# A change to a kernel

A Trainium2 kernel in raw Bass. Each change is traced through the code before it is run; then its result is given, and at the end why.

## The inputs

From the reference program:

~~~python
kernel_name = 'mk_decoder_preln_d1_seqx_r8_d90bc3'
~~~

The reference program's inputs, by name, type and shape:

~~~text
x: float32 [64, 64, 128]
ctx_1024: float32 [64, 64, 128]
L0_attn_W_DQ: float32 [128, 32]
L0_attn_b_DQ: float32 [32]
L0_attn_W_UQ: float32 [32, 1024]
L0_attn_b_UQ: float32 [1024]
L0_attn_W_DKV: float32 [128, 32]
L0_attn_b_DKV: float32 [32]
L0_attn_W_UK: float32 [32, 1024]
L0_attn_b_UK: float32 [1024]
L0_attn_W_UV: float32 [32, 1024]
L0_attn_b_UV: float32 [1024]
L0_attn_W_QR: float32 [32, 256]
L0_attn_b_QR: float32 [256]
L0_attn_W_KR: float32 [128, 32]
L0_attn_b_KR: float32 [32]
L0_attn_W_O: float32 [1024, 128]
L0_attn_b_O: float32 [128]
L0_xattn_Wg: float32 [128, 8]
L0_xattn_bg: float32 [8]
L0_xattn_W1: float32 [8, 128, 512]
L0_xattn_b1: float32 [8, 512]
L0_xattn_W2: float32 [8, 512, 128]
L0_xattn_b2: float32 [8, 128]
L0_ffn_gate_w: float32 [32, 128]
L0_ffn_gate_bias: float32 [32]
L0_ffn_w_gate: float32 [32, 64, 128]
L0_ffn_w_up: float32 [32, 64, 128]
L0_ffn_w_down: float32 [32, 128, 64]
L0_ffn_sh_gate: float32 [128, 128]
L0_ffn_sh_up: float32 [128, 128]
L0_ffn_sh_down: float32 [128, 128]
~~~

## The kernel

This version passes the check below. Parts that the changes do not touch are left out, as marked.

~~~python
import math
from contextlib import ExitStack
import concourse.bass as bass
from concourse import mybir
F32 = mybir.dt.float32
F32R = mybir.dt.float32r
U32 = mybir.dt.uint32
I32 = mybir.dt.int32
ALU = mybir.AluOpType
ACT = mybir.ActivationFunctionType
AX = mybir.AxisListType
ds = bass.ds
P = 128
T, D = 4096, 128
NT = T // P
ST = 512
NS = T // ST
TPS = ST // P
S = 64
SPT = P // S
H, DK, DC, DR = 8, 128, 32, 32
QR = DC + 1
KV = DC + DR
HP = H // 2
KR = S + QR
E1, F1 = 8, 512
FB = F1 // P
NC1 = E1 * FB
NBK = (2 * T + E1 * (ST - 1)) // ST
NCB = NBK * FB
E2, I2 = 32, 64
NP2 = E2 // 2
NC2 = NP2 + 1
GR, GE, TOPG = 8, 4, 4
NG = NC2 // 4 * 3 + 1
NP = 6
FB2 = (0, 1, 4, 5)
SCALE2 = 2.5
EPS = 1e-5
# ... lines 40 to 46 stand in the diff
NV = NT - 3
NQ = 4
CTX = dict(turn=(-6, -4, -3, -2), copy=(-4, -3, -2, -1), product=(-3, -2, -1, 0), read=(-2, -1, 0, 1), back=(1, 2))
PARTS = ((0, 4), (4, 8), (8, 16), (16, 32))
def head_steps(n, names):
    return [(name, (n - offset) // TPS, part) for name in names for offset, part in HEAD[name]
            if (n - offset) % TPS == 0 and 0 <= (n - offset) // TPS < NS]
# ... lines 54 to 67 stand in the diff
    steps = [(name, 1) for name, s in FIRST.items() if divmod(s, NC2) == (i, p)]
    return steps + [(name, j) for name, s in SLOTS.items() if name not in ("accS", "tp", "x2")
                    for j in [i + 1 if s >= 0 else i + 2] if s % NC2 == p and 2 <= j < NS]
def weighted_at():
    steps, done = {}, 0
    for n in range(NS * NC2):
        left = NS * NC2 - 1 - n
# ... lines 75 to 80 stand in the diff
    for n, some in weighted_at().items():
        here = [m for m in some if m % NC2 in HALVES and 1 <= m // NC2 < NS - 1]
        steps[n + SPLIT] = [(m, k + i) for i, m in enumerate(here)]
        k += len(here)
    return steps
class Chain:
    def __init__(self, eng, sem, per=0):
        self.eng, self.sem, self.per, self.base, self.k = eng, sem, per, 0, 0
    def round(self, j):
        self.base, self.k = j * self.per, 0
    def done(self, ins):
        self.k += 1
        ins.then_inc(self.sem, 1)
        self.eng.wait_ge(self.sem, self.base + self.k)
    def end(self):
        assert self.k == self.per, (self.k, self.per)
def decoder_kernel(nc, x, ctx_in, W_DQ, b_DQ, W_UQ, b_UQ, W_DKV, b_DKV, W_UK, b_UK, W_UV, b_UV, W_QR, b_QR,
                   W_KR, b_KR, W_O, b_O, Wg, bg, W1, b1, W2, b2, gate_w, gate_bias, w_gate, w_up, w_down,
                   sh_gate, sh_up, sh_down, out):
    def tiles(ap):
        return ap.rearrange("b s d -> (b s) d").rearrange("(t p) d -> p t d", p=P)
    def row(ap):
        return ap.rearrange("(o n) -> o n", o=1)
    def col(ap):
        return ap.rearrange("(n o) -> n o", o=1)
    x_v, out_v, ctx_v = tiles(x), tiles(out), tiles(ctx_in)
    xs = nc.dram_tensor("x_sorted", (NBK * ST, D), F32, kind="Internal").ap()
    ys = nc.dram_tensor("y_sorted", (NBK * ST, D), F32, kind="Internal").ap()
    cs = nc.dram_tensor("c_rows", (NS, E2, ST), F32, kind="Internal").ap()
    xs_v, ys_v = (z.rearrange("(b p t) d -> b p t d", p=P, t=TPS) for z in (xs, ys))
    with ExitStack() as stack:
        def allocator(st):
            return lambda name, shape, dt=F32: st.enter_context(nc.sbuf_tensor(name, shape, dt))
        sb = allocator(stack)
        bank = [stack.enter_context(nc.psum_tensor(f"bank{i}", [P, 512], F32)) for i in range(4)]
        score_banks = stack.enter_context(nc.psum_tensor("score_banks", [P, 2, 512], F32))
        bank += [score_banks[:, i, :] for i in range(2)]
        pair_banks = stack.enter_context(nc.psum_tensor("pair_banks", [P, 2, 512], F32))
        bank += [pair_banks[:, i, :] for i in range(2)]
        x_all = sb("x_all", [P, NT, D])
        bT = sb("bT", [P, E1, FB + 1])
        gwT = sb("gwT", [P, E2])
        gbias = sb("gbias", [P, E2])
        ident = sb("ident", [P, P])
        before = sb("before", [P, GR, GR])
        mhalf = sb("mhalf", [P, NT])
        meps = sb("meps", [P, TPS])
        spare = sb("spare", [P, 1])
        one = sb("one", [P, 1])
        warm = sb("warm", [P, 1])
        mv1 = sb("mv1", [P, NT, 2])
        nm1 = sb("nm1", [P, NT])
        wts = sb("wts", [P, NT, 2])
        posi = sb("posi", [P, NT, 2], U32)
        ebi = sb("ebi", [P, NBK], I32)
        wraw = sb("wraw", [P, WB, 2, F1])
        bcur = sb("bcur", [P, BB, FB + 1])
        with ExitStack() as outer:
# ... lines 139 to 166 left out
            ctxb = a("ctxb", [P, NS, TPS, P])
# ... lines 168 to 209 left out
        with ExitStack() as st:
            a = allocator(st)
            Gh, Gl = (a(n, [P, NC2, P], F32R) for n in ("Gh", "Gl"))
            Uh, Ul = (a(n, [P, NC2, P], F32R) for n in ("Uh", "Ul"))
            Dn = a("Dn", [P, NC2, P])
            Dh, Dl = (a(n, [P, len(HALVES), P], F32R) for n in ("Dh", "Dl"))
            t_h, t_l = (a(n, [P, HB2, ST], F32R) for n in ("t_h", "t_l"))
            yg = a("yg", [P, 2, TPS, 2, D])
            fxh, fxl = (a(n, [P, 2 * ST], F32R) for n in ("fxh", "fxl"))
            cT = a("cT", [P, P])
            lgS = a("lgS", [P, P])
            cw = a("cw", [P, TPS, E2])
            r_s = a("r_s", [P, RB2, ST])
            rc_s = a("rc_s", [P, CB2, ST])
            t_s = a("t_s", [P, TB2, ST])
            accS = a("accS", [P, ST])
# ... lines 226 to 270 left out
        A = {n: sem("at_" + n) for n in (
            "xn xo xT xh xl kv_ps kvs kvh kv cq_ps cq k_ps kst v_ps vh s_ps max sm exp sum rden p pv pT_ps ph "
            "u_ps uh o_ps x1 bst mva eps rstd xs").split()}
        B = {n: sem("f1_" + n) for n in (
            "xT_ps xh xl up r hl dn yT yt_ps ysb w1h w1l w2h w2l").split()}
        F = {n: sem("f2_" + n) for n in (
            "up gate act rc t th tl dn accS tp x2 cmb1 cmb bst pstat prstd pnb pxn pxT_ps fxh xT fxl lg lgS back sc cw c_ps cT "
# ... lines 278 to 283 left out
        def f2_dst(g):
# ... lines 285 to 288 left out
            return [(hi[:, NP2:NC2, :], lo[:, NP2:NC2, :] if lo is not None else None, slice(n, n + 1))
# ... lines 290 to 298 left out
        def _(sp):
# ... lines 300 to 318 left out
            for i in range(4, NS):
# ... lines 320 to 374 left out
            def store_out(i):
                sp.wait_ge(F["x2"], i + 1)
                sp.dma_start(out_v[:, i * TPS:(i + 1) * TPS, :], x_all[:, i * TPS:(i + 1) * TPS, :]).then_inc(s_out, 16)
            def spread_c(j):
                sp.wait_ge(F["cT"], j + 1)
                for t in range(TPS):
                    sp.dma_start(cs[j][:, t * P:(t + 1) * P], cT[t * E2:(t + 1) * E2, :]).then_inc(s_cs, 16)
                sp.wait_ge(s_cs, 16 * TPS * (j + 1))
                rows = cs[j].rearrange("(k q) t -> q k t", q=2)
                for g in range(NBG):
                    at = slice(g * BG, (g + 1) * BG)
                    if j >= 1:
                        sp.wait_ge(F["t"], (j - 1) * NC2 + g * BG + 12)
# ... lines 388 to 394 left out
            for j in range(1, NS):
# ... lines 396 to 398 left out
            store_out(NS - 2)
            store_out(NS - 1)
            sp.wait_ge(s_out, 16 * NS)
        @block.gpsimd
        def _(pool):
# ... lines 404 to 433 left out
            pool.memset(one[:, :], 1.0)
            pool.memset(vf[:, :, :, :, :], 0.0).then_inc(s_zeros, 1)
            pool.memset(wraw[:, WB - 1, 0, :], 0.0).then_inc(s_zeros, 1)
            pool.iota(rev[:, :], pattern=[[-1, E1]], base=E1, channel_multiplier=0,
                      allow_small_or_imprecise_dtypes=True).then_inc(s_consts, 1)
            ch.done(pool.memset(before[:, :, :], 1.0))
            pool.affine_select(out=before[:, :, :], in_=before[:, :, :], compare_op=ALU.is_gt, fill=0.0,
                               base=0, pattern=[[1, GR], [-1, GR]], channel_multiplier=0).then_inc(s_consts, 1)
            pool.iota(thr[:, :], pattern=[[ST, E1]], base=0, channel_multiplier=0,
                      allow_small_or_imprecise_dtypes=True).then_inc(s_consts, 1)
            pool.iota(blk[:, :], pattern=[[1, NBK]], base=0, channel_multiplier=0,
                      allow_small_or_imprecise_dtypes=True).then_inc(s_consts, 1)
            pool.memset(onesM[:, :], 1.0).then_inc(s_consts, 1)
            ch.done(pool.memset(tri[:, :], 1.0))
            pool.affine_select(out=tri[:, :], in_=tri[:, :], compare_op=ALU.is_gt, fill=0.0, base=0,
                               pattern=[[1, P]], channel_multiplier=-1).then_inc(s_consts, 1)
            def normalise_p(n):
                pool.wait_ge(A["rden"], n + 1)
                at = sm[:, n % NP, :].rearrange("p (h t) -> p h t", h=H)
                pool.tensor_tensor(at, at, rden[:, n % NP, :, :].to_broadcast([P, H, S]), ALU.mult)\
                    .then_inc(A["p"], 1)
            def rstd_pair(m):
                pool.wait_ge(A["eps"], m // 2 + 1)
                at = mva[:, (m - 1) % 8:(m - 1) % 8 + 2, 1]
                pool.tensor_tensor(at, at, mhalf[:, 0:2], ALU.pow).then_inc(A["rstd"], 1)
            def scatter(m):
                pool.wait_ge(A["xs"], m + 1)
                if m == 0:
                    pool.wait_ge(s_pos, 1)
                    pool.wait_ge(s_zero, 16)
                for c in range(2):
                    pool.indirect_dma_start(out=xs, out_offset=bass.IndirectOffsetOnAxis(ap=posi[:, m, c:c + 1], axis=0),
                                            in_=xsb[:, m % SC, :], in_offset=None).then_inc(s_sc[m % SC], 16)
            def router1_positions():
                pool.wait_ge(s_cnt, 1)
                pool.wait_ge(s_base, 1)
                ch.done(pool.tensor_tensor(pa[:, :, :], pa[:, :, :], nbase[:, :].unsqueeze(2).to_broadcast([P, E1, NT]),
                                           ALU.add))
                for c, chosen in enumerate((pick, pick2)):
                    ch.done(pool.tensor_tensor(chosen[:, :, :], pa[:, :, :].rearrange("p e t -> p t e"),
                                               chosen[:, :, :], ALU.mult))
                    ch.done(pool.tensor_tensor(fold[:, :, :], chosen[:, :, 0:4], chosen[:, :, 4:8], ALU.add))
                    ch.done(pool.tensor_tensor(fold[:, :, 0:2], fold[:, :, 0:2], fold[:, :, 2:4], ALU.add))
                    ch.done(pool.tensor_tensor(posf[:, :, c:c + 1], fold[:, :, 0:1], fold[:, :, 1:2], ALU.add))
                pool.tensor_copy(posi[:, :, :], posf[:, :, :]).then_inc(s_pos, 1)
            def add_out_bias(m):
                pool.wait_ge(A["xn"], m + 1)
                xr = x_all[:, m * TPS:(m + 1) * TPS, :]
                pool.tensor_tensor(xr, xr, obb[:, :].unsqueeze(1).to_broadcast([P, TPS, D]), ALU.add).then_inc(A["xo"], 1)
            rstd1(3)
            for n in range(NT + TAIL):
                m = n - LAG["norm"]
                if 0 <= m < NV:
                    normalise_p(m)
                if n == 4:
                    pool.wait_ge(s_N, 2)
                if 4 <= n < 4 + PB:
# ... lines 491 to 502 stand in the diff
                if part == 0 and b >= 2:
                    pool.wait_ge(B["up"], FB * (b - 1))
                if part == 1 and b >= 2:
                    pool.wait_ge(B["dn"], FB * (b - 1))
                pool.tensor_scalar((W1h, W2h)[part][:, b % 2, :], wraw[:, b % WB, part, :], 1.0, 0.0, ALU.mult,
                                   ALU.add).then_inc(B[("w1h", "w2h")[part]], 1)
            def w2_low(b):
                pool.wait_ge(B["w2h"], b + 1)
                pool.tensor_tensor(W2l[:, b % 2, :], wraw[:, b % WB, 1, :], W2h[:, b % 2, :].bitcast(F32),
                                   ALU.subtract).then_inc(B["w2l"], 1)
            def w1_low(b):
                pool.wait_ge(B["w1h"], b + 1)
                pool.tensor_tensor(W1l[:, b % 2, :], wraw[:, b % WB, 0, :], W1h[:, b % 2, :].bitcast(F32),
                                   ALU.subtract).then_inc(B["w1l"], 1)
            for b in range(2):
                w_high(b, 0)
                w1_low(b)
                w_high(b, 1)
                w2_low(b)
            for b in range(2, NBK):
                w_high(b, 0)
                w1_low(b)
                w_high(b, 1)
                w2_low(b)
            pool.wait_ge(s_y[0], 16 * ((NBK + 1) // 2))
            pool.wait_ge(s_y[1], 16 * (NBK // 2))
            def gather(j, t):
                if j >= 2 and t == 0:
                    pool.wait_ge(F["cmb"], TPS + 2 * (j - 2))
                for c in range(2):
                    pool.indirect_dma_start(
                        out=yg[:, j % 2, t, c, :], out_offset=None, in_=ys,
                        in_offset=bass.IndirectOffsetOnAxis(ap=posi[:, j * TPS + t, c:c + 1], axis=0))\
                        .then_inc(s_yg0[t] if j == 0 else s_yg[j % 2][t // 2], 16)
            def rstd(j):
                pool.wait_ge(F["pstat"], j + 1)
                pool.tensor_tensor(mvp[:, :, 1], mvp[:, :, 1], meps[:, :], ALU.add).then_inc(F["prstd"], 1)
                pool.wait_ge(F["prstd"], 2 * j + 1)
                pool.tensor_tensor(mvp[:, :, 1], mvp[:, :, 1], mhalf[:, 0:TPS], ALU.pow).then_inc(F["prstd"], 1)
            def combine(j, h):
                pool.wait_ge(s_yg[j % 2][h], 64 * ((j + 1) // 2))
                t = slice(j * TPS + 2 * h, j * TPS + 2 * h + 2)
                for c in range(2):
                    for u in (2 * h, 2 * h + 1):
                        ch.done(pool.tensor_scalar(yg[:, j % 2, u, c, :], yg[:, j % 2, u, c, :],
                                                   wts[:, j * TPS + u, c:c + 1], 0.0, ALU.mult, ALU.add))
                    ins = pool.tensor_tensor(x_all[:, t, :], x_all[:, t, :], yg[:, j % 2, 2 * h:2 * h + 2, c, :], ALU.add)
                    if c == 0:
                        ch.done(ins)
                ins.then_inc(F["cmb"], 1)
            for t in range(TPS):
                gather(0, t)
            gather(1, 0)
            rstd(0)
            for t in range(1, TPS):
                gather(1, t)
            for h in range(2):
                combine(1, h)
            rstd(1)
            for i in range(NS):
                for p in range(NC2):
                    for name, j in steps_at(i, p):
                        if name == "prstd":
                            rstd(j)
                    if i + 2 < NS and p % 2 == 0 and p < 8:
                        gather(i + 2, p // 2)
                    if i + 2 < NS and p in (8, 9):
                        combine(i + 2, p - 8)
        @block.scalar
        def _(act):
# ... lines 573 to 663 left out
            def exponent(n):
                act.wait_ge(A["sm"], n + 1)
                at = sm[:, n % NP, :]
                act.activation(at, at, ACT.Exp, scale=SM_SCALE).then_inc(A["exp"], 1)
# ... lines 668 to 677 left out
            for n in range(-LEAD, NT + TAIL):
# ... lines 679 to 690 left out
                if 0 <= n - LAG["u"] < NT:
                    values(n - LAG["u"])
                if 0 <= n - LAG["pT"] < NT:
                    transposed_p(n - LAG["pT"])
                if 0 <= n - LAG["exp"] < NT:
                    exponent(n - LAG["exp"])
# ... lines 697 to 746 left out
            def prep_c(j):
                act.wait_ge(F["c_ps"], j + 1)
                if j >= 1:
                    act.wait_ge(s_cs, 16 * TPS * j)
                copy(cT[:, :], bank[7][:, 0:P]).then_inc(F["cT"], 1)
            def acc_out(j):
                act.wait_ge(F["dn"], (j + 1) * NC2)
                if j >= 1:
                    act.wait_ge(F["tp"], j)
                copy(accS[:, :], bank[6][:, :]).then_inc(F["accS"], 1)
# ... lines 757 to 766 left out
            def silu(n):
                act.wait_ge(F["gate"], n + 1)
                if n >= RB2:
                    act.wait_ge(F["rc"], n - RB2 + 1)
                act.activation(r_s[:, n % RB2, :], bank[n % 3][:, :], ACT.Silu).then_inc(F["act"], 1)
            halved = halved_at()
            def high_t(m, k):
                act.wait_ge(F["t"], m + 1)
                if k >= HB2:
                    act.wait_ge(F["dn"], halves[k - HB2] + 1)
                copy(t_h[:, k % HB2, :], t_s[:, m % TB2, :]).then_inc(F["th"], 1)
            halves = [m for some in halved.values() for m, _ in some]
# ... lines 779 to 781 left out
            for i in range(NS):
                for p in range(NC2):
                    n = i * NC2 + p
                    if i >= 1 and p == SLOTS["accS"]:
                        acc_out(i - 1)
                    for name, j in steps_at(i, p):
# ... lines 788 to 795 left out
                        if name == "cT":
# ... lines 797 to 801 left out
            acc_out(NS - 1)
        @block.vector
        def _(dve):
# ... lines 805 to 956 left out
            def scaled(m):
                dve.wait_ge(A["rstd"], m // 2 + 1)
                if m >= SC:
                    dve.wait_ge(s_sc[m % SC], 32 * (m // SC))
                ts(xsb[:, m % SC, :], x_all[:, m, :], mva[:, m % 8, 0:1], mva[:, m % 8, 1:2],
                   ALU.subtract, ALU.mult).then_inc(A["xs"], 1)
            def summed(n):
                b = n % NP
                dve.wait_ge(A["exp"], n + 1)
                dve.tensor_reduce(ssum[:, b, :, :], sm[:, b, :].rearrange("p (h t) -> p h t", h=H), AX.X, ALU.add)\
                    .then_inc(A["sum"], 1)
            def maximum(n):
                b = n % NP
                banked = score_banks[:, :, 0:HP * S].rearrange("p j (k t) -> p j k t", k=HP)
                top = smax[:, b, :, :].rearrange("p (j k) o -> p j k o", j=2)
                dve.wait_ge(A["s_ps"], n + 1)
                dve.tensor_reduce(top, banked, AX.X, ALU.max).then_inc(A["max"], 1)
                dve.wait_ge(A["max"], n + 1)
                if n >= NP:
                    dve.wait_ge(A["pT_ps"], n - NP + 1)
                tt(sm[:, b, :].rearrange("p (j k t) -> p j k t", j=2, k=HP), banked, top.to_broadcast([P, 2, HP, S]),
                   ALU.subtract).then_inc(A["sm"], 1)
            for n in range(-LEAD, NT + TAIL):
                if n == -8:
                    keys_low()
                    negated_mean1(2)
                o, u, m = n - LAG["out"], n - LAG["sum"], n - LAG["xs"]
                if n == 6:
                    router1_counts()
                if 0 <= o < NT:
                    residual1(o)
                if 0 <= u < NT:
                    summed(u)
                if 0 <= o < NT:
                    dve.wait_ge(A["x1"], o + 1)
                    dve.bn_stats(st6a[:, o % 2, :], x_all[:, o, :]).then_inc(A["bst"], 1)
                if 0 <= u < NT:
                    dve.wait_ge(A["sum"], u + 1)
                    dve.reciprocal(rden[:, u % NP, :, :], ssum[:, u % NP, :, :]).then_inc(A["rden"], 1)
                    if u >= NV:
                        dve.wait_ge(A["rden"], u + 1)
                        at = sm[:, u % NP, :].rearrange("p (h t) -> p h t", h=H)
                        tt(at, at, rden[:, u % NP, :, :].to_broadcast([P, H, S]), ALU.mult).then_inc(A["pv"], 1)
                if 0 <= o < NT:
                    dve.wait_ge(A["bst"], o + 1)
                    dve.bn_aggr(mva[:, o % 8, :], st6a[:, o % 2, :]).then_inc(A["mva"], 1)
                    if o % 2 == 1:
                        dve.wait_ge(A["mva"], o + 1)
                        at = mva[:, (o - 1) % 8:(o - 1) % 8 + 2, 1]
                        ts(at, at, EPS, None, ALU.add).then_inc(A["eps"], 1)
                if 0 <= n < NT:
                    maximum(n)
                for name, j, part in head_steps(n, ("xl", "kvlo")):
                    if name != "kvlo" or j != 2:
                        head(name, j, part)
                if n == 3:
                    head("kvlo", 2, 0)
                if n in CTX["copy"]:
                    context(CTX["copy"].index(n))
                statistics_rest(n)
# ... lines 1017 to 1024 stand in the diff
            def y_out(b):
                dve.wait_ge(B["dn"], FB * (b + 1))
                if b >= 2:
                    dve.wait_ge(B["yt_ps"], b - 1)
                ts(yT[:, b % 2, :], bank[2 + b % 2][:, :], bcur[:, b % BB, FB:FB + 1], None, ALU.add).then_inc(B["yT"], 1)
            sorted_low(0)
            for n in range(NCB + LAG1 + 1):
                b, c = n // FB, n % FB
                if c == 0 and 0 <= b - 2 < NBK:
                    y_out(b - 2)
                if n >= NCB:
                    continue
                if c == 2 and b + 1 < NBK:
                    sorted_low(b + 1)
                dve.wait_ge(B["r"], n + 1)
                tt(h1l[:, n % NB1, :], gate_bank1(n)[:, :], h1h[:, n % NB1, :].bitcast(F32), ALU.subtract)\
                    .then_inc(B["hl"], 1)
            for g in range(NG):
                dve.wait_ge(s_f2ps, g + 1)
                if g // 4 == 2:
                    if g in (9, 10):
                        at = slice((g - 9) * 4, (g - 8) * 4)
                        dve.wait_ge(s_f2h, g)
                        tt(Dl[:, at, :], f2_bank(g), Dh[:, at, :].bitcast(F32), ALU.subtract)
                    for hi, lo, part in f2_dst(g):
                        ins = dve.tensor_copy(hi, f2_bank(g)[:, part, :])
                else:
                    dve.wait_ge(s_f2h, g + 1 if g < 8 else 11)
                    for hi, lo, part in f2_dst(g):
                        if lo is not None:
                            ins = tt(lo, f2_bank(g)[:, part, :], hi.bitcast(F32), ALU.subtract)
                ins.then_inc(s_f2l, 1)
            pc = Chain(dve, F["chain"])
            def row_statistics(j, h):
                dve.wait_ge(F["cmb"], TPS + 2 * (j - 1) + h + 1)
                for t in (2 * h, 2 * h + 1):
                    ins = dve.bn_stats(st6p[:, t, :], x_all[:, j * TPS + t, :])
                ins.then_inc(F["bst"], 1)
            def aggregate(j):
                dve.wait_ge(F["bst"], TPS + 2 * j)
                dve.wait_ge(F["pxn"], j)
                for t in range(TPS):
                    ins = dve.bn_aggr(mvp[:, t, :], st6p[:, t, :])
                ins.then_inc(F["pstat"], 1)
            def negated_mean(j):
                dve.wait_ge(F["prstd"], 2 * (j + 1))
                if j >= 1:
                    dve.wait_ge(F["pxn"], j)
                dve.scalar_tensor_tensor(nb[:, :, :], mvp[:, :, 0:1], -1.0, mvp[:, :, 1:2], ALU.mult, ALU.mult)\
                    .then_inc(F["pnb"], 1)
            def low_x(j):
                dve.wait_ge(F["fxh"], j + 1)
                dve.wait_ge(F["xT"], j + 1)
                at = slice((j % 2) * ST, (j % 2 + 1) * ST)
                tt(fxl[:, at], bank[7][:, :], fxh[:, at].bitcast(F32), ALU.subtract).then_inc(F["fxl"], 1)
            def residual(j):
                dve.wait_ge(F["tp"], j + 1)
                xr = x_all[:, j * TPS:(j + 1) * TPS, :]
                tt(xr, xr, bank[7][:, :].rearrange("p (t d) -> p t d", t=TPS), ALU.add).then_inc(F["x2"], 1)
# ... lines 1084 to 1114 left out
            def route_weights(j):
# ... lines 1116 to 1120 left out
                if j >= 1:
                    dve.wait_ge(F["c_ps"], j)
# ... lines 1123 to 1125 left out
            prep = dict(cmbA=lambda j: row_statistics(j, 0), cmbB=lambda j: row_statistics(j, 1), paggr=aggregate, pnb=negated_mean,
                        fxl=low_x, rt_a=route_groups, rt_b=route_rank, rt_c=route_experts, rt_d=route_weights)
            def gated(n):
                dve.wait_ge(F["act"], n + 1)
                dve.wait_ge(F["up"], n + 1)
                if n >= CB2:
                    dve.wait_ge(F["t"], n - CB2 + 1)
                tt(rc_s[:, n % CB2, :], r_s[:, n % RB2, :], bank[3 + n % 3][:, :], ALU.mult).then_inc(F["rc"], 1)
            def weighted(n):
                i, p = n // NC2, n % NC2
                if n >= TB2:
                    dve.wait_ge(F["dn"], n - TB2 + 1)
                dve.wait_ge(F["rc"], n + 1)
                if p == 0:
                    dve.tensor_copy(t_s[:, n % TB2, :], rc_s[:, n % CB2, :]).then_inc(F["t"], 1)
                    return
                if (p - 1) % BG == 0:
                    g = (p - 1) // BG
                    dve.wait_ge(s_bc[g % 4], 32 * (i * NBG // 4 + g // 4 + 1))
                tt(t_s[:, n % TB2, :], rc_s[:, n % CB2, :], bcb[:, p - 1, :], ALU.mult).then_inc(F["t"], 1)
            def combine_first(t):
                dve.wait_ge(s_yg0[t], 32)
                for c in range(2):
                    if c == 1:
                        dve.wait_ge(F["cmb1"], t + 1)
                    xr = x_all[:, t, :]
                    dve.scalar_tensor_tensor(xr, yg[:, 0, t, c, :], wts[:, t, c:c + 1], xr, ALU.mult, ALU.add)\
                        .then_inc(F[("cmb1", "cmb")[c]], 1)
                dve.wait_ge(F["cmb"], t + 1)
                dve.bn_stats(st6p[:, t, :], x_all[:, t, :]).then_inc(F["bst"], 1)
                dve.wait_ge(F["bst"], t + 1)
                ins = dve.bn_aggr(mvp[:, t, :], st6p[:, t, :])
                if t == TPS - 1:
                    ins.then_inc(F["pstat"], 1)
            def normalise_first():
                for t in range(2):
                    ins = ts(xnp[:, t, :], x_all[:, t, :], mvp[:, t, 0:1], mvp[:, t, 1:2], ALU.subtract, ALU.mult)
                ins.then_inc(F["pxv"], 1)
            def features_first():
                dve.wait_ge(F["pxT_ps"], 1)
                dve.tensor_copy(xTt[:, :], bank[5][:, :]).then_inc(F["xT"], 1)
            for t in range(TPS):
                combine_first(t)
            negated_mean(0)
            normalise_first()
            features_first()
            low_x(0)
            route_groups(0)
            route_rank(0)
            gated(0)
            route_experts(0)
            gated(1)
            route_weights(0)
            gated(2)
            def low_t(m, k):
                dve.wait_ge(F["th"], k + 1)
                if k >= HB2:
                    dve.wait_ge(F["dn"], halves[k - HB2] + 1)
                tt(t_l[:, k % HB2, :], t_s[:, m % TB2, :], t_h[:, k % HB2, :].bitcast(F32), ALU.subtract)\
                    .then_inc(F["tl"], 1)
            steps, halved = weighted_at(), halved_at()
            halves = [m for some in halved.values() for m, _ in some]
            for i in range(NS):
                for p in range(NC2):
                    n = i * NC2 + p
# ... lines 1191 to 1204 stand in the diff
            mm = pe.matmul
            def transpose(dst, src):
                n = src.shape[0]
                return pe.transpose(dst, src, ident[0:n, 0:n])
            def unread(where, count):
                for _ in range(count):
                    mm(where[:, 0:P], ident[:, :], ident[:, :], start=True, stop=True)
            pe.wait_ge(s_ident, 1)
            unread(bank[6], 5)
            pe.wait_ge(s_heads, 16 * 6)
            for n, w in enumerate((wq_a, wk_a, wv_a)):
                for h in range(H):
                    ins = transpose(bank[3 + n][:, h * QR:(h + 1) * QR], w[:, h, :])
                ins.then_inc(s_hps, 1)
            unread(bank[6], 2)
            pe.wait_ge(s_hqk, 2)
            for h in range(H):
                for r in range(2):
                    mm(bank[3][r * S:r * S + DC, h * S:(h + 1) * S], hk[:, h, :], hq[:, h, :], start=True, stop=True)
            pe.wait_ge(s_rope, 16 * 2)
            for h in range(H):
                for r in range(2):
                    mm(bank[3][r * S + DC:(r + 1) * S, h * S:(h + 1) * S], wqr_a[:, h, :], ident[0:QR, 0:S],
                       start=True, stop=True)
            for h in range(H):
                j, k = h // HP, h % HP
                ins = mm(bank[4][j * S:(j + 1) * S, k:k + 1], hq[:, h, :], hkb[:, h, :], start=True, stop=True)
            ins.then_inc(s_gps, 1)
            unread(bank[6], 3)
            def spread_rows():
                pe.wait_ge(s_consts, 3)
                pe.wait_ge(s_small, N_SMALL)
                for at, r in ((64, gbrow), (48, brow)):
                    mm(bank[0][:, at:at + r.shape[1]], ones_r[:, :], r[:, :], start=True, stop=True)
                transpose(bank[0][:, 0:NC1], b1f[:, :])
                transpose(bank[0][:, 192:192 + E1], b2r[:, :])
                transpose(bank[0][:, 128:128 + E2], gwf[:, :]).then_inc(s_rows, 1)
            def context(q):
                if q >= 1:
                    pe.wait_ge(s_cxT, q)
                pe.wait_ge(s_ctx[q], 32)
                for i in range(2):
                    for t in range(TPS):
                        ins = transpose(pair_banks[:, i, t * P:(t + 1) * P], ctxb[:, 2 * q + i, t, :])
                ins.then_inc(s_ctp, 1)
            def logits1(q):
                pe.wait_ge(s_cxT, q + 1)
                if q == 0:
                    pe.wait_ge(s_consts, 2)
                    pe.wait_ge(s_rowsS, 2)
                if q >= 1:
                    pe.wait_ge(s_lgT, q)
                for i in range(2):
                    at = i * P
                    for t in range(TPS):
                        ins = mm(bank[0][t * DC:(t + 1) * DC, at:at + P], wg_a[:, :], cxT[:, q % 2, i, t * P:(t + 1) * P],
                                 start=True, stop=True)
# ... lines 1262 to 1296 left out
            def head(name, m, part):
# ... lines 1298 to 1331 left out
                if name == "v":
                    pe.wait_ge(A["kvh"], m + 1)
                    pe.wait_ge(A["xl"], min(m + 2, NS))
# ... lines 1335 to 1393 left out
            for n in range(-LEAD, NT + TAIL):
                if 0 <= n - LAG["out"] < NT and n != 6:
                    output(n - LAG["out"])
                if 0 <= n - LAG["pT"] < NT:
                    transposed_p(n - LAG["pT"])
                for step in head_steps(n, ("xT", "kv", "cq", "keys", "v")):
                    head(*step)
                if 0 <= n - LAG["u"] < NT:
                    values(n - LAG["u"])
                if 0 <= n < NT:
                    score(n)
                if n == 6:
                    output(n - LAG["out"])
# ... lines 1407 to 1458 left out
                if b >= 1:
                    pe.wait_ge(B["ysb"], b)
                for t in range(TPS):
                    ins = transpose(bank[7][:, t * P:(t + 1) * P], yT[:, b % 2, t * P:(t + 1) * P])
                ins.then_inc(B["yt_ps"], 1)
            to_features(0)
            unread(bank[2], 5)
            for n in range(NCB + LAG1 + 3):
                if n == FB:
                    unread(bank[2], 2)
                b, c = n // FB, n % FB
                if c == 2 and b + 1 < NBK:
                    to_features(b + 1)
                if n < NCB:
                    expert_up(n)
                if 0 <= n - LAG1 < NCB:
                    expert_down(n - LAG1)
                if c == 1 and 0 <= b - 2 < NBK:
                    to_tokens1(b - 2)
            pe.wait_ge(s_late, 16 * (NG - 1 + 3))
            for g in range(NG):
                if g >= 4:
                    pe.wait_ge(s_f2l, g - 3)
                for c in range(4 if g < NG - 1 else 3):
                    ins = transpose(f2_bank(g)[:, c, :], f2_raw(g)[:, c, :])
                ins.then_inc(s_f2ps, 1)
            halves = [m for some in halved_at().values() for m, _ in some]
            def weights_of(p):
                return NP2 if p == 0 else p - 1
            def up_product(i, p):
                n, w = i * NC2 + p, weights_of(p)
                at = slice((i % 2) * ST, (i % 2 + 1) * ST)
                xh_, xl_ = fxh[:, at], fxl[:, at]
                if p == 0:
                    pe.wait_ge(F["fxl"], i + 1)
                if n >= 3:
                    pe.wait_ge(F["act"], n - 2)
                three(bank[n % 3][:, :], Gh[:, w, :], Gl[:, w, :], xh_, xl_).then_inc(F["gate"], 1)
                if n >= 3:
                    pe.wait_ge(F["rc"], n - 2)
                if n == 1:
                    pe.wait_ge(F["sc"], 1)
                three(bank[3 + n % 3][:, :], Uh[:, w, :], Ul[:, w, :], xh_, xl_).then_inc(F["up"], 1)
            def down_product(n):
                j, p = n // NC2, n % NC2
                pe.wait_ge(F["t"], n + 1)
                if p == 0 and j >= 1:
                    pe.wait_ge(F["accS"], j)
                if n in halves:
                    k = halves.index(n)
                    pe.wait_ge(F["tl"], k + 1)
                    w = p - HALVES[0]
                    ins = three(bank[6][:, :], Dh[:, w, :], Dl[:, w, :], t_h[:, k % HB2, :],
                                t_l[:, k % HB2, :], start=False, stop=False)
                else:
                    ins = mm(bank[6][:, :], Dn[:, weights_of(p), :], t_s[:, n % TB2, :], start=(p == 0),
                             stop=(p == NC2 - 1))
                ins.then_inc(F["dn"], 1)
            def to_tokens(j):
                pe.wait_ge(F["accS"], j + 1)
                if j + 2 < NS:
                    pe.wait_ge(F["cT"], j + 3)
                for t in range(TPS):
                    ins = transpose(bank[7][:, t * P:(t + 1) * P], accS[:, t * P:(t + 1) * P])
                ins.then_inc(F["tp"], 1)
            def prep_x(j):
                pe.wait_ge(F["pxn"], j + 1)
                if j >= 1:
                    pe.wait_ge(F["cT"], j)
                if j >= 3:
                    pe.wait_ge(F["x2"], j - 2)
                if j == 0:
                    pe.wait_ge(F["pxv"], 1)
                    for t in range(TPS):
                        transpose(bank[5][:, t * P:(t + 1) * P], xnp[:, t, :])
                for t in range(TPS):
                    ins = transpose(bank[7][:, t * P:(t + 1) * P], xnp[:, t, :])
                ins.then_inc(F["pxT_ps"], 1)
            def prep_logits(j):
                pe.wait_ge(F["xT"], j + 1)
                if j >= 1:
                    pe.wait_ge(F["fxl"], j + 1)
                for t in range(TPS):
                    ins = mm(logit_bank(j)[t * E2:(t + 1) * E2, 0:P], gwT[:, :], xTt[:, t * P:(t + 1) * P],
                             start=True, stop=True)
                ins.then_inc(F["lg"], 1)
            def prep_back(j):
                pe.wait_ge(F["lgS"], j + 1)
                transpose(logit_bank(j)[:, P:2 * P], lgS[:, :]).then_inc(F["back"], 1)
            def prep_c(j):
                pe.wait_ge(F["cw"], j + 1)
                transpose(bank[7][:, 0:P], cw[:, :, :].rearrange("p t e -> p (t e)")).then_inc(F["c_ps"], 1)
            pe.wait_ge(s_f2l, NG)
            for t in range(TPS):
                pe.wait_ge(s_yg0[t], 32)
                unread(bank[6], 6 if t < TPS - 1 else 3)
            for ready in (F["bst"], F["pstat"], F["prstd"], F["pnb"]):
                pe.wait_ge(ready, TPS if ready is F["bst"] else 1)
                unread(bank[6], 2)
            prep_x(0)
            prep_logits(0)
            prep_back(0)
# ... lines 1561 to 1567 stand in the diff
                    if i >= 1 and p == SLOTS["tp"]:
                        to_tokens(i - 1)
                    for name, j in steps_at(i, p):
                        if name == "pxT_ps":
                            prep_x(j)
                        if name == "lg":
                            prep_logits(j)
                        if name == "back":
                            prep_back(j)
                        if name == "c_ps":
# ... lines 1578 to 1587 stand in the diff
_INS = ["x", "ctx_1024", "L0_attn_W_DQ", "L0_attn_b_DQ", "L0_attn_W_UQ", "L0_attn_b_UQ", "L0_attn_W_DKV",
        "L0_attn_b_DKV", "L0_attn_W_UK", "L0_attn_b_UK", "L0_attn_W_UV", "L0_attn_b_UV", "L0_attn_W_QR",
        "L0_attn_b_QR", "L0_attn_W_KR", "L0_attn_b_KR", "L0_attn_W_O", "L0_attn_b_O", "L0_xattn_Wg", "L0_xattn_bg",
        "L0_xattn_W1", "L0_xattn_b1", "L0_xattn_W2", "L0_xattn_b2", "L0_ffn_gate_w", "L0_ffn_gate_bias",
        "L0_ffn_w_gate", "L0_ffn_w_up", "L0_ffn_w_down", "L0_ffn_sh_gate", "L0_ffn_sh_up", "L0_ffn_sh_down"]
def kernel(**inputs):
    import numpy as _np
    import concourse.bacc as _bacc
    from concourse.bass_utils import run_bass_kernel_spmd as _run
    nc = _bacc.Bacc("TRN2", target_bir_lowering=False, num_devices=1)
    arrays, args = {}, []
    for name in _INS:
        a = _np.ascontiguousarray(inputs[name])
        arrays[f"in_{name}"] = a
        args.append(nc.dram_tensor(f"in_{name}", a.shape, mybir.dt.from_np(a.dtype), kind="ExternalInput").ap())
    args.append(nc.dram_tensor("out_0", (64, 64, 128), F32, kind="ExternalOutput").ap())
    decoder_kernel(nc, *args)
    r = _run(nc, [arrays], core_ids=[0])
    return r.results[0]["out_0"]
~~~

## The check

Each version is built for the chip and then run in the instruction-level simulator with its race detector on. The run must end, and the outputs must be finite and agree with the reference within bounds. A version can fail by a data race, a semaphore race, a deadlock, NaN or inf, wrong values, a read of memory that it has not written, or a refusal by the build. The simulator fills memory that was never written with NaN and refuses most reads of bytes that still belong to an earlier tile.

## Change 1, to the kernel above

~~~diff
--- before.py
+++ after.py
@@ -40,7 +40,8 @@
 HEAD = dict(xn=((-12, 0), (-11, 1), (-9, 2), (-9, 3)), xT=((-7, 0),), xh=((-6, 0),), xl=((-6, 0),), kv=((-5, 0),),
             cq=((-5, 0),), kvS=((-4, 0),), cqS=((-3, 0),), kvlo=((-4, 0),),
             keys=((-3, 0), (-3, 1), (-2, 2), (-2, 3)), kst=((-2, 0), (-2, 1), (-1, 2), (-1, 3)), v=((0, 0),), vh=((1, 0),))
-LAG = dict(exp=1, sum=2, norm=3, pT=4, u=5, out=6, rstd=6, xs=8, scatter=9)
+LAG = dict(exp=1, sum=2, norm=3, pT=4, u=5, out=6, rstd=7, xs=8, scatter=9)
+LATE = NT - 4
 LEAD = 12
 TAIL = 10
 PB = 4
@@ -54,14 +55,15 @@
 SM_SCALE = 1.0 / math.sqrt(DK + DR)
 HUGE = 1e30
 LAG1, NB1, WB, XB, BB = 4, 6, 3, 3, 6
-LAG2, RB2, CB2, TB2 = 6, 4, 11, 8
-SPLIT, HB2, HALVES = 3, 5, range(5, 13)
+LAG2, RB2, CB2, TB2 = 5, 4, 11, 8
+FAST, GROWN = 3, (8, 10)
+SPLIT, HB2, HALVES = 2, 5, range(5, 13)
 BEHIND, EARLY = 8, 5
 SC = 4
 BG = 2
 NBG = NP2 // BG
 SLOTS = dict(cmbA=-3, cmbB=-3, paggr=-2, prstd=-2, pnb=0, pxn=1, pxT_ps=3, pxT=3, fxl=4, lg=6, lgS=6, back=7, sc=8, rt_a=9,
-             rt_b=10, rt_c=11, rt_d=12, c_ps=14, cT=14, accS=14, tp=15, x2=16)
+             rt_b=10, rt_c=11, rt_d=12, c_ps=15, cT=15, accS=13, tp=16, x2=16)
 FIRST = dict(cmbA=4, cmbB=4, paggr=4, pnb=5, pxn=6, pxT_ps=8, pxT=8, fxl=9, lg=10, lgS=10, back=11, sc=11, rt_a=12, rt_b=13,
              rt_c=14, rt_d=15, c_ps=18, cT=18)
 def steps_at(i, p):
@@ -75,6 +77,13 @@
         last = max(1, done, n + 1 - min(BEHIND, left))
         steps[n], done = range(done, last), last
     assert done == NS * NC2
+    return steps
+def down_at():
+    steps = {n: [] for n in range(NS * NC2 + LAG2)}
+    for n, some in weighted_at().items():
+        for m in some:
+            steps[n + FAST + sum(m >= at for at in GROWN)].append(m)
+    assert FAST + len(GROWN) == LAG2
     return steps
 def halved_at():
     steps, k = {}, 0
@@ -491,12 +500,14 @@
                     add_out_bias(n - 4)
                 if n == 7:
                     router1_positions()
-                m = n - LAG["scatter"]
-                if 0 <= m < NT:
-                    scatter(m)
-                m = n - LAG["rstd"]
-                if 0 <= m < NT and m % 2 == 1:
-                    rstd_pair(m)
+                o, e = n - LAG["rstd"], n - LAG["scatter"]
+                if 0 <= o < LATE and o % 2 == 1:
+                    rstd_pair(o)
+                if 0 <= e < NT and e % 2 == 0:
+                    scatter(e)
+                    if LATE <= e + 3 < NT:
+                        rstd_pair(e + 3)
+                    scatter(e + 1)
             def w_high(b, part):
                 if part == 0:
                     pool.wait_ge(s_w[b % WB], 48 * (b // WB + 1))
@@ -1017,8 +1028,9 @@
                 router1(n)
                 if n % TPS == 0 and PB <= (n - 4) // TPS < NS:
                     add_out_bias((n - 4) // TPS)
-                if 0 <= m < NT:
+                if 0 <= m < NT and m % 2 == 0:
                     scaled(m)
+                    scaled(m + 1)
             def sorted_low(b):
                 dve.wait_ge(B["xh"], b + 1)
                 tt(xl[:, b % 2, :], bank[6][:, :], xh[:, b % 2, :].bitcast(F32), ALU.subtract).then_inc(B["xl"], 1)
@@ -1191,14 +1203,14 @@
                     for name, j in steps_at(i, p):
                         if name in prep:
                             prep[name](j)
-                    if i >= 1 and p == SLOTS["x2"]:
-                        residual(i - 1)
                     if n >= 3:
                         gated(n)
                     for m in steps[n]:
                         weighted(m)
                     for m, k in halved.get(n, ()):
                         low_t(m, k)
+                    if i >= 1 and p == SLOTS["x2"]:
+                        residual(i - 1)
             residual(NS - 1)
         @block.tensor
         def _(pe):
@@ -1561,7 +1573,7 @@
             for p in range(EARLY):
                 up_product(0, p)
             prep_c(0)
-            steps = weighted_at()
+            steps = down_at()
             for i in range(NS):
                 for p in range(NC2):
                     n = i * NC2 + p
@@ -1578,10 +1590,9 @@
                             prep_c(j)
                     if n >= EARLY:
                         up_product(i, p)
-                    if n >= LAG2:
-                        for m in steps[n - LAG2]:
-                            down_product(m)
-            for n in range(NS * NC2 - LAG2, NS * NC2):
+                    for m in steps[n]:
+                        down_product(m)
+            for n in range(NS * NC2, NS * NC2 + LAG2):
                 for m in steps[n]:
                     down_product(m)
             to_tokens(NS - 1)
~~~

### Trace

1. The hunks in order.
 - `LAG["rstd"]` goes 6→7 and `LATE = 28` is new (`mva`, `A["rstd"]`).
 - `LAG2` 6→5, `FAST`/`GROWN` are new, `SPLIT` 3→2. `c_ps`, `cT` 14→15, `accS` 14→13, `tp` 15→16; `x2` stays 16 (banks 6 and 7, `accS`, `cT`).
 - `down_at()` is new (schedule of `down_product`, bank 6, `F["dn"]`).
 - Pool: `rstd_pair` and `scatter` go in pairs (`mva`, `xsb`, `s_sc`).
 - Vector: `scaled(m)`, `scaled(m + 1)` on even m (`xsb`, `A["xs"]`).
 - Vector: `residual(i - 1)` moves from before `gated`/`weighted`/`low_t` to after them (bank 7, `x_all`, `F["x2"]`).
 - Tensor: `steps = down_at()`, `for m in steps[n]`, tail `range(136, 141)`.

2. Are all 16 `rstd_pair` calls made, in order? `0 <= o < 28`, odd, gives 1..27 at n = 8..34. `LATE <= e + 3 < NT` gives 29 at e = 26 (n = 35) and 31 at e = 28 (n = 37). That is 14 + 2 = 16, ascending. Scatters cover e = 0..30 in twos, the last at n = 39 of 42. Complete.

3. Can Pool and Vector block each other? `scaled(m)` at Vector step m+8 waits `A["rstd"]` ≥ m//2+1, from `rstd_pair(m+1)` at Pool step m+8, which waits `eps` from Vector step m+7. Pool's earlier `scatter(m-2)`, `scatter(m-1)` at step m+7 need `xs` from Vector step m+6. Late case: `rstd_pair(31)` stands behind `scatter(28)`, needing `xs` ≥ 29 from Vector step 36; `scaled(30)` is at step 38. `scaled(m+1)` waits `s_sc` for `scatter(m-3)`, issued at Pool step m+5. No cycle.

4. Is `mva` or `xsb` overwritten early? `bn_aggr` for tile o is at Vector step o+6; tile o-8 was scaled by step o, after its `rstd` wait. For `xsb`, `dve.wait_ge(s_sc[m % SC], 32 * (m // SC))` runs in each of the two `scaled` calls. `x_all` of tile m+1 got its residual at step m+7, earlier on Vector, and the `bst`/`mva` waits follow it. Safe.

5. `weighted_at`: 0 at step 0, m at step m+8 for 1..119, then two per step: 120,121 at 128, up to 134,135 at 135. `down_at`: 0 at 3; 1..7 at m+11; 8 at 20; 9 at 21; 10..119 at m+13; 134,135 at 140. It is monotone, so `dn` counts match indices. The largest key is 140, inside 136+5 entries. All 136 are emitted.

6. Does the shorter lag starve anything? Middle trip m = 60: weighted at Vector step 68, `low_t` if halved at 70, down at Tensor step 73. The `TB2` wait in `weighted(m)` needs down(m-8), at Tensor step m+5, against Vector step m+8. Tail: `weighted(135)` needs `dn` ≥ 128, down(127), weighted at 131 and down at 136; `up_product(135)` needs only `rc` ≥ 133. The `t_h`/`t_l` ring of 5 waits for down(m-5) at Tensor step m+8, against step m+10. No cycle in the printed lines; the placement of `silu` and `high_t` in the scalar loop is left out.

7. Does `accS` at 13 fit? `acc_out(i-1)` waits `dn` ≥ 17i; down(17i-1) is at Tensor step 17i+12. `down_product(17i)` at step 17i+13 waits `accS` ≥ i, given at the start of scalar step 17i+13. For i = 1: down(16) at 29, copy at 30, down(17) at 30. It fits.

8. Bank 7 in a middle trip, i = 3. `prep_c(4)` writes at p = 15, and scalar copies it to `cT`. `to_tokens(2)` at p = 16 waits `cT` ≥ 5, so that copy is finished. `residual(2)` then reads bank 7. The next writer is `prep_x(5)` at i = 4, p = 3, which waits `x2` ≥ 3, exactly `residual(2)`. Ordered.

9. Bank 7 at the end, where `prep_x` no longer runs. `to_tokens(6)` at step 135 comes after `residual(5)` (Vector step 118): it waits `accS` ≥ 7, which needs `dn` ≥ 119, which needs `t` ≥ 119 from `weighted(118)` at Vector step 126, later in Vector's queue. The Trainium skill calls that queue strict FIFO, and `t` increments on completion. Ordered.

10. And `to_tokens(7)` against `residual(6)`? It writes bank 7 by `transpose(bank[7][:, t * P:(t + 1) * P], ...)` after `pe.wait_ge(F["accS"], j + 1)`; `if j + 2 < NS` is false for j = 7, and there is no `x2` wait. `accS` = 8 comes from `acc_out(7)`, waiting `dn` ≥ 136 and `tp` ≥ 7. `tp` = 7 says only that the transposes which `residual(6)` reads have been written. `dn` = 136 needs `t` = 136, from `weighted(135)` at Vector step 135.

11. Where is `residual(6)` relative to that? In the old text it stood before `weighted` in step 135, so `t` = 136 implied that its read of bank 7 was over. Now the order in step 135 is `gated(135)`, `weighted(134)`, `weighted(135)`, then `residual(6)`. The last increment Tensor can observe through `t`, `dn`, `accS` comes from an instruction before the read. `residual(6)` increments only `x2`; in the printed code that is awaited by `store_out` and by `prep_x`, whose last call is j = 7 at i = 6. `low_t` gives no edge: halved groups end at i = 6.

12. Could `residual(6)` be covered in another way? `acc_out` and `to_tokens` are printed in full, and Tensor's tail is down products followed directly by `to_tokens(NS - 1)`. So the Vector read of bank 7 and the Tensor write of all its columns are unordered. In time, Vector probably reads while Tensor still has down products, so values may be right, but no semaphore enforces it. The Trainium skill also says a TensorE write with a VectorE read on one bank and quadrant at once is a collision.

13. Weighing: the pair schedule, down lag and new slots close. The moved `residual` removes the only ordering of the last bank 7 reuse, on every schedule. The forecast is a data race reported on bank 7 between `residual(6)` and `to_tokens(7)`; the remaining doubt is whether the detector counts a pair unordered but probably apart in time.

Verdict before the run: it fails with a data race (chance of passing: 12 in 100).

### Result

The version failed with a data race.

~~~text
PsumBankConflict: PSUM bank conflict (core 0): PE WRITE(pair_banks) and the earlier DVE READ(pair_banks) both use PSUM bank 7, partitions 0-31, and nothing orders them: the earlier instruction is DVE instruction #1247 and engine PE is only synchronized with DVE instructions through #1246.
Prior Instruction I-6711 : DVE TensorTensor wait:S[f2_tp]>=7 out=[dt.float32@x_all_set+3072:[[4096, 128], [1, 512]]] in=[dt.float32@x_all_set+3072:[[4096, 128], [1, 512]], dt.float32@pair_banks_set+512:[[1024, 128], [1, 512]]] op=AluOpType.add  update:S[f2_x2]++1
Current Instruction I-10882 :  PE Matmult wait:S[f2_accS]>=8 out=[dt.float32@pair_banks_set+512:[[1024, 128], [1, 128]]] in=[dt.float32@ident_set:[[128, 128], [1, 128]], dt.float32@accS_set:[[512, 128], [1, 128]]] start_tensor_calc=True stop_tensor_calc=True is_transpose=True tile_size=(128, 128) tile_position=(0, 0) 
~~~

## Trying a fix

Steps 10 to 12 found it: `f2_tp`>=7 and `x_all_set+3072` mark `residual(6)`, DVE #1247; `f2_accS`>=8 marks `to_tokens(7)`; PE knows DVE only through #1246. The repair makes `to_tokens` wait for `x2` at the bank's write, keeping the moved `residual`.

~~~diff
--- before.py
+++ after.py
@@ -1529,4 +1529,6 @@
             def to_tokens(j):
                 pe.wait_ge(F["accS"], j + 1)
+                if j >= 1:
+                    pe.wait_ge(F["x2"], j)
                 if j + 2 < NS:
                     pe.wait_ge(F["cT"], j + 3)
~~~

Count `j` of `x2` is completed by `residual(j - 1)`, which needs only `tp` >= j from the previous `to_tokens`, so no cycle arises. `residual(j)` cannot raise `x2` before this call's `tp`, so the count is exact. For j = 7 the bank 7 read is finished before the first transpose. The reported write is close to the end, which leaves little room for a hidden fault beyond the last residual and store. Chance of passing: 95 in 100.

The patched version passed the check.

The run confirms that the fault is gone and that the new wait causes no deadlock in the simulator; the patched version was not run on a chip. The patch cures. Its wait for j = 1 to 6 repeats an order already there, so only j = 7 needs it. "which needs only `tp` >= j" is too narrow: at j = 7, `residual(6)` also stands behind `weighted(135)` in Vector's queue. That call waits for `dn` >= 128, which `down_product(127)` gives ahead of `to_tokens(7)` in Tensor's queue, so there is still no cycle.

## Why change 1 failed

A writer on another engine that reuses a bank must be ordered after the last reader's completion, for example through that reader's increment or the increment of a later compute instruction on the reader's engine; an increment by an instruction ahead of that reader does not cover it. The rule comes from the message and from the Trainium skill's page "PSUM — Partial Sum Buffer", where such an overlap raises `PSUM_COLLISION` and spoils reads. Before the change `residual` stood ahead of `weighted`, so `t` = 136 implied that its read was finished.

On a chip. Nothing enforces the order; whether the two would meet in time was not run; down products, an `accS` copy and semaphore hops usually lie between them.

The trace in hindsight. The forecast was right, for the real cause. Steps 10 and 11 decided it.

Step 6 is right in "down(m-8), at Tensor step m+5": for m = 60, down(52) is at 52+13 = 65. It is false in part in "down(m-5) at Tensor step m+8", which treats the ring of halves as contiguous. Halved products are p = 5..12, so for p = 5..9 the fifth-previous half is m-14, down at m-1 (from i = 2 on; at i = 1 these have no such wait); only p = 10..12 fit the step's numbers. For p = 5..9 the wait is met earlier than the step says, so its conclusion is unchanged.

Step 13's doubt, whether an unordered pair probably apart in time is reported, is settled: it is. Steps 6 and 7 rested partly on the left-out scalar loop; the patched version, with the same schedule, settles them for the simulator.

To carry over. When a reader is moved behind the instruction whose semaphore a later writer waits on, directly or through other engines, recheck each reuse of the buffer, above all the last one, where the usual wait (here in `prep_x`) no longer runs.
